# A change to a kernel

A Trainium2 kernel in Tile for eight cores. Each change is traced through the code before it is run; then its result is given, and at the end why.

## The inputs

From the reference program:

~~~python
kernel_name = 'mk_pixart_resid_d1_seqx_r4_f05788'
~~~

The reference program's inputs, by name, type and shape, before any split over the cores:

~~~text
x: bfloat16 [2, 1024, 256]
cond_1024: bfloat16 [2, 256]
ctx_1024: bfloat16 [2, 154, 256]
L0_xcond_q_mu: bfloat16 [1, 1, 256]
L0_xcond_q_logsig: bfloat16 [1, 1, 256]
L0_xcond_lnkv_g: bfloat16 [256]
L0_xcond_lnkv_b: bfloat16 [256]
L0_xcond_lnq_g: bfloat16 [256]
L0_xcond_lnq_b: bfloat16 [256]
L0_xcond_lnm_g: bfloat16 [256]
L0_xcond_lnm_b: bfloat16 [256]
L0_xcond_lnp_g: bfloat16 [256]
L0_xcond_lnp_b: bfloat16 [256]
L0_xcond_wk: bfloat16 [256, 256]
L0_xcond_bk: bfloat16 [256]
L0_xcond_wv: bfloat16 [256, 256]
L0_xcond_bv: bfloat16 [256]
L0_xcond_wq: bfloat16 [256, 256]
L0_xcond_bq: bfloat16 [256]
L0_xcond_wu: bfloat16 [256, 256]
L0_xcond_bu: bfloat16 [256]
L0_xcond_w1: bfloat16 [256, 256]
L0_xcond_b1: bfloat16 [256]
L0_xcond_w2: bfloat16 [256, 256]
L0_xcond_b2: bfloat16 [256]
L0_ffn_gate_w: bfloat16 [32, 256]
L0_ffn_gate_bias: bfloat16 [32]
L0_ffn_w_gate: bfloat16 [32, 128, 256]
L0_ffn_w_up: bfloat16 [32, 128, 256]
L0_ffn_w_down: bfloat16 [32, 256, 128]
L0_ffn_sh_gate: bfloat16 [256, 256]
L0_ffn_sh_up: bfloat16 [256, 256]
L0_ffn_sh_down: bfloat16 [256, 256]
~~~

## The kernel

This version passes the check below.

~~~python
import numpy as np
import concourse.bass as bass
from concourse import mybir
from concourse.masks import make_identity
BF = mybir.dt.bfloat16
F32 = mybir.dt.float32
FR = mybir.dt.float32r
AF = mybir.ActivationFunctionType
OP = mybir.AluOpType
AX = mybir.AxisListType
ALL = [list(range(8))]
NP = 77
LNEXP, GELU = "natural_log_exp_and_others", "gelu_and_others"
def input_shard_spec():
    e = ("core_a", "core_b", "hbm")
    return {
        "x": ("core_a", ("core_b", "hbm"), None),
        "cond_1024": ("core_a", None),
        "ctx_1024": ("core_a", None, None),
        "L0_ffn_w_gate": (e, None, None),
        "L0_ffn_w_up": (e, None, None),
        "L0_ffn_w_down": (e, None, None),
    }
def kernel(tc, ins, outs):
    nc = tc.nc
    V, A, G, T, S = nc.vector, nc.scalar, nc.gpsimd, nc.tensor, nc.sync
    out = outs[0]
    X = lambda n: ins["L0_xcond_" + n].ap()
    W = lambda n: ins["L0_ffn_" + n].ap()
    with tc.sbuf_pool(name="per", bufs=1) as P, tc.sbuf_pool(name="wk", bufs=2) as K, \
            tc.sbuf_pool(name="wk4", bufs=4) as K4, \
            tc.tile_pool(name="dr", bufs=1, space=bass.MemoryType.DRAM) as D, \
            tc.psum_pool(name="ps", bufs=2) as Q:
        every = [P.tile([128, 8, 768], BF, name=f"every{e}") for e in range(4)]
        stx = [P.tile([128, 8, 4], F32, name=f"stx{t}") for t in range(3)]
        yall = [P.tile([128, 8, n], BF, name=f"yall{j}") for j, n in enumerate((256, 256))]
        with tc.collective(replica_groups=ALL, sems=10,
                           shared_outs=[t[:] for t in every + stx + yall]) as cc:
            ET = mybir.EngineType
            with tc.manual_schedule(engines={ET.Activation}):
                with tc.manual_schedule(engines={ET.PE, ET.DVE, ET.Pool}):
                    r = body(tc, nc, V, A, G, T, S, ins, out, X, W, P, K, Q, every, stx, yall, cc)
                    ffn(tc, nc, V, A, G, T, S, out, P, K, K4, D, every, yall, cc, *r)
def body(tc, nc, V, A, G, T, S, ins, out, X, W, P, K, Q, every, stx, yall, cc):
    pid = V.partition_id()
    off = nc.s_assert_le((pid >> 2) << 2, 4)
    def bank(tag, shape, dt=F32):
        return Q.tile(shape, dt, tag=tag, name=tag)
    raw = {}
    def vec(eng, t, i, n):
        eng.dma_start(out=t[i:i + 1, :], in_=X(n).unsqueeze(0))
    def mat(eng, name, src):
        t = P.tile([128, 2, 256], BF, name="raw_" + name)
        eng.dma_start(out=t[:], in_=src.rearrange("(c p) j -> p c j", p=128))
        raw[name] = t
    def bcast(eng, name, src):
        t = P.tile([128, src.shape[-1]], BF, name="bc_" + name)
        eng.dma_start(out=t[:], in_=src.partition_broadcast(128))
        return t
    ctx = P.tile([NP, 2, 256], BF, name="ctx")
    S.dma_start(out=ctx[:], in_=ins["ctx_1024"].ap()[0].rearrange("(p j) d -> p j d", j=2))
    x = P.tile([128, 2, 256], BF, name="x")
    A.dma_start(out=x[:], in_=ins["x"].ap()[0].rearrange("(p j) d -> p j d", j=2))
    VN = [["lnkv_g", "lnkv_b"], ["bk", "bv"], ["lnm_g", "lnm_b", "b1"]]
    vecs = [P.tile([len(v), 256], BF, name=f"vecs{i}") for i, v in enumerate(VN)]
    for i, n in enumerate(VN[0]):
        vec(S, vecs[0], i, n)
    ls_b = bcast(S, "ls", X("q_logsig")[0, 0])
    mat(S, "wk", X("wk"))
    mat(S, "wq", X("wq"))
    mu_b = bcast(S, "mu", X("q_mu")[0, 0])
    for i, n in enumerate(VN[1]):
        vec(S, vecs[1], i, n)
    lq_b = bcast(S, "lq", X("lnq_g"))
    mat(S, "wv", X("wv"))
    mat(S, "wu", X("wu"))
    idf = P.tile([128, 128], F32, name="idf")
    make_identity(nc, idf[:])
    for i, n in enumerate(VN[2]):
        vec(G, vecs[2], i, n)
    rows = P.tile([3, 256], BF, name="rows")
    G.dma_start(out=rows[0:1], in_=X("bu").unsqueeze(0))
    G.dma_start(out=rows[1:2], in_=X("b2").unsqueeze(0))
    G.dma_start(out=rows[2:3], in_=ins["cond_1024"].ap())
    mat(S, "w1", X("w1"))
    mat(S, "w2", X("w2"))
    wnat = P.tile([128, 4, 768], BF, name="wnat")
    S.dma_start(out=wnat[:, :, 0:256], in_=W("w_gate").rearrange("e i h -> i e h"))
    S.dma_start(out=wnat[:, :, 256:512], in_=W("w_up").rearrange("e i h -> i e h"))
    for c in range(2):
        S.dma_start(
            out=wnat[:, :, 512 + c * 128:640 + c * 128],
            in_=W("w_down")[:, c * 128:(c + 1) * 128, :].rearrange("e h i -> h e i"))
    gp_b = bcast(S, "gp", X("lnp_g"))
    bp_b = bcast(S, "bp", X("lnp_b"))
    gwn = P.tile([32, 256], BF, name="gwn")
    S.dma_start(out=gwn[:], in_=W("gate_w"))
    gb_b = bcast(S, "gb", W("gate_bias"))
    mat(S, "shg", W("sh_gate"))
    mat(S, "shu", W("sh_up"))
    mat(S, "shd", W("sh_down"))
    A.preload_act_table_set(LNEXP)
    one77 = P.tile([128, 128], F32, name="one77")
    V.memset(one77[:], 1.0)
    eps77 = P.tile([NP, 128], FR, name="eps77")
    V.tensor_scalar(out=eps77[:], in0=one77[:NP], scalar1=1e-8, scalar2=None, op0=OP.mult)
    mean_r = P.tile([128, 128], FR, name="mean_r")
    V.tensor_scalar(out=mean_r[:], in0=one77[:], scalar1=1.0 / 256, scalar2=None, op0=OP.mult)
    mhalf = P.tile([128, 2], F32, name="mhalf")
    V.memset(mhalf[:], -0.5)
    epst = P.tile([128, 1], F32, name="epst")
    V.memset(epst[:], 1e-5)
    stl = [P.tile([128, 4], F32, name=f"st{t}") for t in range(3)]
    for t in stl:
        V.memset(t[:], 0.0)
    VU = P.tile([NP, 2, 258], FR, name="VU")
    for m in range(2):
        V.tensor_copy(out=VU[:, m, 256:258], in_=one77[:NP, 0:2])
    idb = P.tile([128, 128], BF, name="idb")
    V.tensor_copy(out=idb[:], in_=idf[:])
    sel = P.tile([3, 2], FR, name="sel")
    V.tensor_copy(out=sel[:, 0:1], in_=idf[:3, 0:1])
    V.tensor_tensor(out=sel[:, 1:2], in0=idf[:3, 1:2], in1=idf[:3, 2:3], op=OP.add)
    tie = P.tile([128, 32], F32, name="tie")
    G.iota(tie[:], pattern=[[1, 32]], base=0, channel_multiplier=0, allow_small_or_imprecise_dtypes=True)
    G.tensor_scalar(out=tie[:], in0=tie[:], scalar1=-1e-30, scalar2=None, op0=OP.mult)
    def rsq(src, np_, name, scale=1.0):
        n = src.shape[1]
        l = K.tile([128, n], F32, name=name + "l")
        r = K.tile([128, n], F32, name=name + "r")
        A.activation(out=l[:np_], in_=src, func=AF.Ln, bias=epst[:np_], scale=scale)
        A.activation(out=r[:np_], in_=l[:np_], func=AF.Exp, scale=-0.5)
        return r
    def bn(s, np_, name):
        st = K.tile([128, 6], F32, name=name + "st")
        V.bn_stats(out=st[:np_], in_=s)
        return st
    def agg(st, np_, name):
        mv = K.tile([128, 2], F32, name=name + "mv")
        V.bn_aggr(out=mv[:np_], in_=st[:np_])
        return mv
    def mstat(s, name):
        return agg(bn(s, 128, name), 128, name)
    J = range(2)
    cst = [bn(ctx[:, j], NP, f"lc{j}") for j in J]
    cmv = [agg(cst[j], NP, f"lc{j}") for j in J]
    cr_ = [rsq(cmv[j][:NP, 1:2], NP, f"lc{j}") for j in J]
    E_b = P.tile([128, 256], F32, name="E_b")
    A.activation(out=E_b[:], in_=ls_b[:], func=AF.Exp)
    xst = [bn(x[:, j], 128, f"lx{j}") for j in J]
    zc = [P.tile([NP, 256], F32, name=f"zc{j}") for j in J]
    for j in J:
        V.tensor_scalar(out=zc[j][:], in0=ctx[:, j], scalar1=cmv[j][:NP, 0:1], scalar2=cr_[j][:NP],
                        op0=OP.subtract, op1=OP.mult)
    xmv = [agg(xst[j], 128, f"lx{j}") for j in J]
    xr = [rsq(xmv[j][:, 1:2], 128, f"lx{j}") for j in J]
    wr = {}
    def conv(name):
        t = P.tile([128, 2, 256], FR, name="r_" + name)
        G.tensor_copy(out=t[:], in_=raw[name][:])
        wr[name] = t
    vcol = [P.tile([128, 2, len(v)], F32, name=f"vcol{i}") for i, v in enumerate(VN)]
    def columns(i, tag="O"):
        n = len(VN[i])
        vps = bank(tag, [128, 2, 4], BF)
        for c in range(2):
            T.transpose(vps[:, c, 0:n], vecs[i][:, c * 128:(c + 1) * 128], idb[:n, :n])
        V.tensor_copy(out=vcol[i][:], in_=vps[:, :, 0:n])
    def col(n, c):
        i = [i for i in range(3) if n in VN[i]][0]
        k = VN[i].index(n)
        return vcol[i][:, c, k:k + 1]
    columns(0)
    N2 = 2 * NP
    xps = [bank("B", [128, 2, NP]) for c in range(2)]
    for c in range(2):
        for j in J:
            T.transpose(xps[c][:, j], zc[j][:, c * 128:(c + 1) * 128], idf[:NP, :NP])
    a0 = []
    def scaled(j):
        a = K.tile([128, 256], F32, name=f"a{j}")
        V.scalar_tensor_tensor(out=a[:], in0=x[:, j], scalar=xmv[j][:, 0:1], in1=E_b[:], op0=OP.subtract, op1=OP.mult)
        a0.append(a)
    s = [None, None]
    def slot(j):
        s[j] = K.tile([128, 256], F32, name=f"s{j}")
        V.scalar_tensor_tensor(out=s[j][:], in0=a0[j][:], scalar=xr[j][:], in1=mu_b[:], op0=OP.mult, op1=OP.add)
    scaled(0)
    xinT = P.tile([128, 2, N2], FR, name="xinT")
    V.tensor_scalar(out=xinT[:, 0], in0=xps[0][:].rearrange("p j n -> p (j n)"),
                    scalar1=col("lnkv_g", 0), scalar2=col("lnkv_b", 0), op0=OP.mult, op1=OP.add)
    A.activation(out=xinT[:, 1], in_=xps[1][:].rearrange("p j n -> p (j n)"), func=AF.Identity,
                 scale=col("lnkv_g", 1), bias=col("lnkv_b", 1))
    conv("wk")
    conv("wv")
    conv("wu")
    rowf = P.tile([3, 256], FR, name="rowf")
    G.tensor_copy(out=rowf[:], in_=rows[:])
    scaled(1)
    wqp = bank("C", [128, 2, 256], BF)
    for c in range(2):
        for d in range(2):
            T.transpose(wqp[:, c, d * 128:(d + 1) * 128], raw["wq"][:, d, c * 128:(c + 1) * 128], idb[:])
    columns(1, "A")
    kps = bank("O", [128, 2, N2])
    for o in range(2):
        for c in range(2):
            T.matmul(kps[:, o], lhsT=wr["wk"][:, c, o * 128:(o + 1) * 128], rhs=xinT[:, c],
                     start=(c == 0), stop=(c == 1))
    vT = P.tile([128, 2, N2], FR, name="vT")
    vps = bank("O", [128, 2, N2])
    for o in range(2):
        for c in range(2):
            T.matmul(vps[:, o], lhsT=wr["wv"][:, c, o * 128:(o + 1) * 128], rhs=xinT[:, c],
                     start=(c == 0), stop=(c == 1))
    wqg = P.tile([128, 2, 256], F32, name="wqg")
    wqs = P.tile([128, 2], F32, name="wqs")
    wqT = P.tile([128, 2, 256], FR, name="wqT")
    for c in range(2):
        V.tensor_tensor_reduce(out=wqg[:, c], in0=wqp[:, c], in1=lq_b[:], scale=16.0, scalar=0.0,
                               op0=OP.mult, op1=OP.add, accum_out=wqs[:, c:c + 1])
    V.tensor_scalar(out=wqs[:], in0=wqs[:], scalar1=-1.0 / 256, scalar2=None, op0=OP.mult)
    slot(0)
    kT = P.tile([128, 2, N2], FR, name="kT")
    A.activation(out=kT[:, 0], in_=kps[:, 0], func=AF.Identity, bias=col("bk", 0), scale=1.0)
    V.tensor_scalar(out=kT[:, 1], in0=kps[:, 1], scalar1=col("bk", 1), scalar2=None, op0=OP.add)
    slot(1)
    for c in range(2):
        A.activation(out=wqT[:, c], in_=wqg[:, c], func=AF.Identity, bias=wqs[:, c:c + 1], scale=1.0)
    for o in range(2):
        A.activation(out=vT[:, o], in_=vps[:, o], func=AF.Identity, bias=col("bv", o), scale=1.0)
    class Stage:
        pass
    def stage_a(logits, first=False):
        g = Stage()
        g.Rb = K.tile([128, 256], F32, name="Rb", bufs=1)
        g.sT = [K.tile([128, 2, 128], FR, name=f"sT{j}", bufs=1) for j in J]
        g.mvs = [mstat(s[j][:], f"lq{j}") for j in J]
        sp = [flip(bank, T, s[j], idf) for j in J]
        rr = []
        for j in J:
            A.copy(out=g.sT[j][:], in_=sp[j][:])
            if j == 1:
                logits(g, None)
            rr.append(rsq(g.mvs[j][:, 1:2], 128, f"lq{j}"))
        rp = []
        if not first:
            logits(g, [(0, 0), (0, 1)])
        rp.append(spread(bank, T, rr[0], idf))
        logits(g, [(0, 0), (0, 1)] if first else [(1, 0)])
        rp.append(spread(bank, T, rr[1], idf))
        logits(g, [(1, 0), (1, 1)] if first else [(1, 1)])
        for j in J:
            A.copy(out=g.Rb[:, j * 128:(j + 1) * 128], in_=rp[j][:])
        return g
    Am = P.tile([128, 2, N2], FR, name="Am")
    def amat(g, l):
        if l is not None:
            return
        aps = [bank("C", [128, N2]) for o in range(2)]
        for o in range(2):
            for c in range(2):
                T.matmul(aps[o][:], lhsT=wqT[:, c, o * 128:(o + 1) * 128], rhs=kT[:, c], start=(c == 0), stop=(c == 1))
        V.tensor_copy(out=Am[:, 0], in_=aps[0][:])
        A.copy(out=Am[:, 1], in_=aps[1][:])
        columns(2)
    def center(dst, src, np_, name, eng):
        mv = agg(bn(src, np_, name), np_, name)
        eng.tensor_scalar(out=dst, in0=src, scalar1=mv[:np_, 0:1], scalar2=None, op0=OP.subtract)
    w1g = P.tile([128, 2, 256], FR, name="w1g")
    b1p = P.tile([128, 2], F32, name="b1p")
    w2c = P.tile([128, 2, 256], FR, name="w2c")
    crow = P.tile([3, 256], FR, name="crow")
    w1u = P.tile([128, 2, 256], FR, name="w1u")
    def prep_a():
        V.tensor_copy(out=lmb[:], in_=vcol[2][:, :, 1])
        for c in range(2):
            G.tensor_scalar(out=w1u[:, c], in0=raw["w1"][:, c], scalar1=col("lnm_g", c), scalar2=None, op0=OP.mult)
    lmb = P.tile([128, 2], BF, name="lmb")
    def prep_vu():
        pss = [bank("A", [NP, 256]) for m in range(2)]
        for m in range(2):
            for c in range(2):
                T.matmul(pss[m][:], lhsT=vT[:, c, m * NP:(m + 1) * NP], rhs=wr["wu"][:, c], start=(c == 0), stop=False)
            T.matmul(pss[m][:], lhsT=sel[:, 0:1].to_broadcast([3, NP]), rhs=rowf[:], start=False, stop=True)
        umv = [agg(bn(pss[m][:], NP, f"vu{m}"), NP, f"vu{m}") for m in range(2)]
        for m in range(2):
            V.tensor_scalar(out=umv[m][:NP, 1:2], in0=umv[m][:NP, 0:1], scalar1=-1.0, scalar2=None, op0=OP.mult)
            A.activation(out=VU[:, m, 0:256], in_=pss[m][:], func=AF.Identity, bias=umv[m][:NP, 1:2], scale=1.0)
    mpb = []
    def prep_mid():
        mp = bank("O", [128, 256])
        for c in range(2):
            T.matmul(mp[:], lhsT=mean_r[:], rhs=w1u[:, c], start=(c == 0), stop=(c == 1))
        bps = bank("O", [128, 2])
        for o in range(2):
            for c in range(2):
                T.matmul(bps[:, o:o + 1], lhsT=raw["w1"][:, c, o * 128:(o + 1) * 128], rhs=lmb[:, c:c + 1],
                         start=(c == 0), stop=(c == 1))
        mpb.extend([mp, bps])
    def prep_w1():
        mp, bps = mpb
        for c in range(2):
            V.tensor_tensor(out=w1g[:, c], in0=w1u[:, c], in1=mp[:], op=OP.subtract)
        V.tensor_tensor(out=b1p[:], in0=bps[:], in1=vcol[2][:, :, 2], op=OP.add)
    def prep_w2():
        center(crow[:], rows[:], 3, "cr", G)
        for c in range(2):
            center(w2c[:, c], raw["w2"][:, c], 128, f"w2{c}", G)
    sh = P.tile([128, 3, 2, 256], BF, name="sh")
    gwT = P.tile([128, 2, 32], BF, name="gwT")
    Bx = [P.tile([128, 256], F32, name=f"Bx{j}") for j in range(2)]
    def expert_in(e):
        tp = bank("O" if e > 1 else "B", [128, 768], BF)
        for b in range(6):
            T.transpose(tp[:, b * 128:(b + 1) * 128], wnat[:, e, b * 128:(b + 1) * 128], idb[:])
        return tp
    def expert_out(e, tp):
        mine = P.tile([128, 768], BF, name=f"mine{e}")
        A.copy(out=mine[:], in_=tp[:])
        cc.remote_dma_broadcast_einops(every[e][:], mine[:], remote_sem=cc.sems[e], repeat="R p f -> S p R f")
        cc.wait_inc(cc.sems[e], 16, acquire=[every[e][:]])
    def shared_in(i):
        tp = bank("O", [128, 2, 256], BF)
        for c in range(2):
            for o in range(2):
                T.transpose(tp[:, c, o * 128:(o + 1) * 128], raw[["shg", "shu", "shd"][i]][:, o, c * 128:(c + 1) * 128],
                            idb[:])
        return tp
    def shared_out(i, tp):
        A.copy(out=sh[:, i], in_=tp[:])
    def gate_in():
        gps = bank("O", [128, 2, 32], BF)
        for c in range(2):
            T.transpose(gps[:, c], gwn[:, c * 128:(c + 1) * 128], idb[:32, :32])
        return gps
    def warm(n):
        ps = bank("A", [128, 512])
        for _ in range(n):
            T.matmul(ps[:], lhsT=idb[:], rhs=raw["wk"][:].rearrange("p c j -> p (c j)"), start=True, stop=True)
    def attention():
        for t in range(3):
            nms = []
            lg = [bank("B", [NP, 256]) for m in range(2)]
            def logits(g, l):
                for j, m in l or []:
                    for c in range(2):
                        T.matmul(lg[m][:, j * 128:(j + 1) * 128], lhsT=Am[:, c, m * NP:(m + 1) * NP],
                                 rhs=g.sT[j][:, c], start=(c == 0), stop=(c == 1))
            if t == 0:
                g = stage_a(lambda g, l: amat(g, l) if l is None else logits(g, l), True)
                prep_a()
            else:
                g = stage_a(logits)
            Rb, mvs = g.Rb, g.mvs
            if t == 1:
                for j in J:
                    G.tensor_tensor(out=Bx[j][:], in0=x[:, j], in1=bp_b[:], op=OP.add)
            st = stl[t]
            e = K.tile([NP, 2, 256], FR, name="e", bufs=1)
            ls = K.tile([NP, 2, 256], F32, name="ls", bufs=1)
            nm = K.tile([NP, 2], F32, name="nm")
            for m in range(2):
                V.tensor_tensor_reduce(out=ls[:, m], in0=lg[m][:], in1=Rb[:NP], scale=1.0, scalar=-3.0e38,
                                       op0=OP.mult, op1=OP.max, accum_out=nm[:, m:m + 1])
                V.tensor_scalar(out=st[:NP, m:m + 1], in0=nm[:, m:m + 1], scalar1=-1.0, scalar2=None, op0=OP.mult)
                A.activation(out=e[:, m], in_=ls[:, m], func=AF.Exp, bias=st[:NP, m:m + 1], scale=1.0,
                             accum_out=st[:NP, 2 + m:3 + m])
            if t == 0:
                prep_vu()
                prep_mid()
            cc.remote_dma_broadcast_einops(stx[t][:], st[:], remote_sem=cc.sems[4 + t], repeat="R p f -> S p R f")
            cc.wait_inc(cc.sems[4 + t], 16, acquire=[stx[t][:]])
            up = [bank("C", [128, 258]) for j in J]
            ti = [expert_in(2 * t), expert_in(2 * t + 1)] if t < 2 else [shared_in(0), shared_in(1)]
            for j in J:
                for m in range(2):
                    T.matmul(up[j][:], lhsT=eps77[:], rhs=VU[:, m], start=(m == 0), stop=False)
            if t:
                warm(6)
            for j in J:
                n_ = K.tile([128, 1], F32, name=f"nms{j}")
                V.tensor_scalar(out=n_[:], in0=mvs[j][:, 0:1], scalar1=-1.0, scalar2=None, op0=OP.mult)
                nms.append((n_, mvs[j]))
            if t == 2:
                shared_out(0, ti[0])
            elif t:
                expert_out(2 * t, ti[0])
            grp = stx[t][:NP, bass.ds(off, 4), :]
            d = K.tile([NP, 2, 4], F32, name="d")
            for c in range(2):
                V.tensor_scalar(out=d[:, c], in0=grp[:, :, c], scalar1=st[:NP, c:c + 1], scalar2=-80.0,
                                op0=OP.subtract, op1=OP.max)
            w = K.tile([NP, 2, 4], F32, name="w")
            A.activation(out=w[:], in_=d[:], func=AF.Exp, scale=-1.0)
            if t == 2:
                shared_out(1, ti[1])
                t2 = shared_in(2)
                shared_out(2, t2)
                t3 = gate_in()
                A.copy(out=gwT[:], in_=t3[:])
            else:
                if t == 0:
                    expert_out(0, ti[0])
                expert_out(2 * t + 1, ti[1])
            ws = K.tile([NP, 2, 4], F32, name="ws")
            Ss = K.tile([NP, 2], F32, name="Ss")
            for c in range(2):
                V.scalar_tensor_tensor(out=ws[:, c], in0=w[:, c], scalar=1.0, in1=grp[:, :, 2 + c],
                                       op0=OP.mult, op1=OP.mult, accum_out=Ss[:, c:c + 1])
            V.reciprocal(out=Ss[:], in_=Ss[:])
            fVU = K.tile([NP, 2, 258], FR, name="fVU", bufs=1)
            for m in range(2):
                V.tensor_scalar(out=fVU[:, m], in0=VU[:, m], scalar1=Ss[:, m:m + 1], scalar2=None, op0=OP.mult)
            if t == 0:
                prep_w1()
            for j in J:
                for m in range(2):
                    T.matmul(up[j][:], lhsT=e[:, m, j * 128:(j + 1) * 128], rhs=fVU[:, m], start=False, stop=(m == 1))
            sn, np_, gT = [], [], []
            for j in J:
                rd = K.tile([128, 1], F32, name=f"rd{j}")
                V.reciprocal(out=rd[:], in_=up[j][:, 256:257])
                q = K.tile([128, 256], F32, name=f"sn{j}")
                V.scalar_tensor_tensor(out=q[:], in0=up[j][:, 0:256], scalar=rd[:], in1=s[j][:], op0=OP.mult,
                                       op1=OP.add)
                sn.append(q)
                np_.append(flip(bank, T, q, idf))
            warm(2)
            m2 = K.tile([128, 2], F32, name="m2")
            for j in J:
                jk = K.tile([128, 256], F32, name=f"jk{j}", bufs=1)
                A.activation(out=jk[:], in_=sn[j][:], func=AF.Square, bias=nms[j][0][:], scale=1.0,
                             accum_out=m2[:, j:j + 1])
            A.preload_act_table_set(GELU)
            v2 = K.tile([128, 2], F32, name="v2")
            G.tensor_scalar(out=v2[:], in0=m2[:], scalar1=1.0 / 256, scalar2=1e-5, op0=OP.mult, op1=OP.add)
            rm = K.tile([128, 2], F32, name="rm")
            G.tensor_tensor(out=rm[:], in0=v2[:], in1=mhalf[:], op=OP.pow)
            op = []
            nT = K.tile([128, 2, 256], FR, name="nT", bufs=1)
            for j in J:
                V.tensor_copy(out=nT[:, :, j * 128:(j + 1) * 128], in_=np_[j][:])
            if t == 0:
                prep_w2()
            hp = [bank("B", [128, 256]) for o in range(2)]
            rp = bank("O", [128, 2, 128])
            Rm = K.tile([128, 256], F32, name="Rm", bufs=1)
            for o in range(2):
                for c in range(2):
                    T.matmul(hp[o][:], lhsT=w1g[:, c, o * 128:(o + 1) * 128], rhs=nT[:, c],
                             start=(c == 0), stop=(c == 1))
                if o == 0:
                    for j in J:
                        T.transpose(rp[:, j], rm[:, j:j + 1].to_broadcast([128, 128]), idf[:])
            warm(2)
            A.copy(out=Rm[:], in_=rp[:].rearrange("p j k -> p (j k)"))
            for o in range(2):
                hh = K.tile([128, 256], F32, name="hh")
                V.tensor_tensor(out=hh[:], in0=hp[o][:], in1=Rm[:], op=OP.mult)
                gT.append(K.tile([128, 256], FR, name=f"gT{o}"))
                A.activation(out=gT[o][:], in_=hh[:], func=AF.Gelu, bias=b1p[:, o:o + 1], scale=1.0)
            for j in J:
                op.append(bank("C", [128, 256]))
                T.matmul(op[j][:], lhsT=sel[:, 1:2].to_broadcast([3, 128]), rhs=crow[:], start=True, stop=False)
            A.preload_act_table_set(LNEXP)
            s3, mv3, r3, a = [], [], [], []
            for c in range(2):
                for j in J:
                    T.matmul(op[j][:], lhsT=gT[c][:, j * 128:(j + 1) * 128], rhs=w2c[:, c], start=False, stop=(c == 1))
            warm(7 if t < 2 else 17)
            for j in J:
                s3.append(K.tile([128, 256], F32, name=f"s3{j}"))
                V.scalar_tensor_tensor(out=s3[j][:], in0=sn[j][:], scalar=nms[j][1][:, 0:1], in1=op[j][:],
                                       op0=OP.subtract, op1=OP.add)
                a.append(K.tile([128, 256], F32, name=f"a{j}"))
                G.tensor_tensor(out=a[j][:], in0=s3[j][:], in1=gp_b[:], op=OP.mult)
            mv3.append(mstat(s3[0][:], "lp0"))
            m3 = K.tile([128, 1], F32, name="m3")
            jk = K.tile([128, 256], F32, name="jk1", bufs=1)
            A.activation(out=jk[:], in_=s3[1][:], func=AF.Square, accum_out=m3[:])
            r3.append(rsq(mv3[0][:, 1:2], 128, "lp0"))
            r3.append(rsq(m3[:], 128, "lp1", scale=1.0 / 256))
            for j in J:
                s[j] = K.tile([128, 256], F32, name=f"s{j}")
                V.scalar_tensor_tensor(out=s[j][:], in0=a[j][:], scalar=r3[j][:], in1=(bp_b if t < 2 else Bx[j])[:],
                                       op0=OP.mult, op1=OP.add)
    attention()
    return s, idf, idb, gb_b, tie, sh, gwT, rsq, agg, bn, bank
def ffn(tc, nc, V, A, G, T, S, out, P, K, K4, D, every, yall, cc, s, idf, idb, gb_b, tie, sh, gwT, rsq, agg, bn, bank):
    J = range(2)
    x2 = s
    st = [bn(x2[j][:], 128, f"lh{j}") for j in J]
    mv = K.tile([128, 2, 2], F32, name="lhmv")
    for j in J:
        V.bn_aggr(out=mv[:, j], in_=st[j][:])
    r = rsq(mv[:, :, 1], 128, "lh")
    A.preload_act_table(AF.Silu)
    hT = P.tile([128, 2, 256], BF, name="hT")
    lo = P.tile([128, 2, 256], BF, name="lo")
    tps = []
    for j in J:
        h = K.tile([128, 256], F32, name=f"z{j}", bufs=1)
        V.tensor_scalar(out=h[:], in0=x2[j][:], scalar1=mv[:, j, 0:1], scalar2=r[:, j:j + 1], op0=OP.subtract,
                        op1=OP.mult)
        tp = bank("C", [128, 2, 128])
        for c in range(2):
            T.transpose(tp[:, c], h[:, c * 128:(c + 1) * 128], idf[:])
        tps.append(tp)
    sl = [slice(j * 128, (j + 1) * 128) for j in J]
    V.tensor_copy(out=hT[:, :, sl[0]], in_=tps[0][:])
    A.copy(out=hT[:, :, sl[1]], in_=tps[1][:])
    for j in J:
        V.tensor_tensor(out=lo[:, :, sl[j]], in0=tps[j][:], in1=hT[:, :, sl[j]], op=OP.subtract)
    act = []
    nb = [0]
    def gate_up(wg, wu, dst):
        gps = bank("A", [128, 2, 256])
        ups = bank("BC"[nb[0] % 2], [128, 2, 256])
        nb[0] += 1
        for ps, w in ((gps, wg), (ups, wu)):
            for q in range(2):
                for c in range(2):
                    T.matmul(ps[:, q], lhsT=w(q, c), rhs=hT[:, c], start=(c == 0), stop=(c == 1))
        sg = K4.tile([128, 2, 256], BF, name="sg")
        A.activation(out=sg[:], in_=gps[:], func=AF.Silu)
        return lambda: V.tensor_tensor(out=dst, in0=ups[:], in1=sg[:], op=OP.mult)
    sac = P.tile([128, 2, 256], BF, name="sac")
    mults = [gate_up(lambda q, c: sh[:, 0, c, q * 128:(q + 1) * 128],
                     lambda q, c: sh[:, 1, c, q * 128:(q + 1) * 128], sac[:])]
    rl = bank("O", [128, 2, 32])
    for j in J:
        for i, a in enumerate((hT, lo)):
            for c in range(2):
                T.matmul(rl[:, j], lhsT=a[:, c, sl[j]], rhs=gwT[:, c], start=(i + c == 0), stop=(i + c == 2))
    th = K.tile([128, 64], F32, name="th")
    A.activation(out=th[:], in_=rl[:].rearrange("p j e -> p (j e)"), func=AF.Tanh, scale=0.5)
    mults.pop()()
    steps, cb = route(K, P, V, th, gb_b, tie)
    acts = [P.tile([128, 4, 256], BF, name=f"act{k}") for k in range(8)]
    cB = [P.tile([128, 32, 128], BF, name=f"cB{j}") for j in J]
    scratch = D.tile([64, 128], BF, name="cscr")
    cT = P.tile([64, 128], BF, name="cT")
    def combine(j, k):
        eng = G if j == 1 and k >= 5 else V
        eng.tensor_tensor(out=acts[k][:, :, sl[j]], in0=acts[k][:, :, sl[j]], in1=cB[j][:, 4 * k:4 * k + 4], op=OP.mult)
    for b in range(16):
        k = b // 2
        e0 = 2 * b
        def wsl(base):
            return lambda q, c: every[(e0 + q) % 4][:, (e0 + q) // 4, base + c * 128:base + (c + 1) * 128]
        mults.append(gate_up(wsl(0), wsl(256), acts[k][:, (b % 2) * 2:(b % 2) * 2 + 2]))
        for _ in range(7):
            if steps:
                steps.pop(0)()
        mults.pop(0)()
        if b == 5:
            assert not steps
            cps = bank("O", [64, 128], BF)
            T.transpose(cps[:], cb[:].rearrange("p j e -> p (j e)"), idb[:])
            V.tensor_copy(out=cT[:], in_=cps[:])
            S.dma_start(out=scratch[:], in_=cT[:])
            for j in J:
                S.dma_start(out=cB[j][:].rearrange("p e t -> p (e t)"),
                            in_=scratch[j * 32:(j + 1) * 32, :].rearrange("e t -> (e t)").partition_broadcast(128))
        if b >= 11:
            for k_ in ((0, 1), (2,), (3, 4), (5,), (6,))[b - 11]:
                combine(0, k_)
    combine(0, 7)
    for k in range(8):
        combine(1, k)
    outr = out[:, :, :].flatten_outer_dims().rearrange("(r p j) d -> p r j d", p=128, j=2)
    def finish(j, o, lo_, hi_):
        y = P.tile([128, hi_ - lo_], BF, name=f"y{j}{lo_}")
        V.tensor_tensor(out=y[:], in0=o[:, 0:hi_ - lo_], in1=x2[j][:, lo_:hi_], op=OP.add)
        yy = yall[j][:, :, lo_:hi_]
        sem = cc.sems[7 + j + (lo_ > 0)]
        cc.remote_dma_broadcast_einops(yy, y[:], remote_sem=sem, repeat="R p f -> S p R f")
        cc.wait_inc(sem, 16, acquire=[yy])
        if hi_ == 256:
            S.dma_start(out=outr[:, :, j, :], in_=yall[j][:])
    def down(j, lo_, hi_):
        o = bank("O", [128, 256])
        n = hi_ - lo_
        for q in range(2):
            T.matmul(o[:, 0:n], lhsT=sac[:, q, sl[j]], rhs=sh[:, 2, q, lo_:hi_], start=(q == 0), stop=False)
        for k in range(8):
            for i in range(4):
                e = 4 * k + i
                T.matmul(o[:, 0:n], lhsT=acts[k][:, i, sl[j]], rhs=every[e % 4][:, e // 4, 512 + lo_:512 + hi_],
                         start=False, stop=(e == 31))
        finish(j, o, lo_, hi_)
    down(0, 0, 256)
    down(1, 0, 128)
    down(1, 128, 256)
def flip(bank, T, z, idf):
    tp = bank("A", [128, 2, 128])
    for c in range(2):
        T.transpose(tp[:, c], z[:, c * 128:(c + 1) * 128], idf[:])
    return tp
def spread(bank, T, r, idf):
    rp = bank("O", [128, 128])
    T.transpose(rp[:], r[:, 0:1].to_broadcast([128, 128]), idf[:])
    return rp
def route(K, P, V, th, gb_b, tie):
    J = range(2)
    def t(n, *sh, dt=F32):
        return K.tile([128, *sh], dt, name=n)
    sc, sb, m, sm = t("sc", 64), t("sb", 16, 2, 2), t("gm", 16, 2), t("gsm", 16, 2)
    g1, g2, t8, mk, e8 = t("g1", 16), t("g2", 16), t("t8", 2, 8), t("mk", 2, 8, 4), t("e8", 2, 8)
    w, sw = t("rw", 2, 32), t("sw", 2)
    cb = P.tile([128, 2, 32], BF, name="cb")
    mf = mk[:].rearrange("p j a b -> p j (a b)")
    b2 = [128, 2, 32]
    steps = [
        lambda: V.tensor_scalar(out=sc[:], in0=th[:], scalar1=0.5, scalar2=0.5, op0=OP.mult, op1=OP.add),
        lambda: V.tensor_tensor(out=sb[:].rearrange("p (j a) b c -> p j (a b c)", j=2),
                                in0=sc[:].rearrange("p (j e) -> p j e", j=2),
                                in1=gb_b[:].unsqueeze(1).to_broadcast(b2), op=OP.add),
        lambda: V.tensor_tensor(out=m[:], in0=sb[:, :, :, 0], in1=sb[:, :, :, 1], op=OP.max),
        lambda: V.tensor_tensor(out=sm[:], in0=sb[:, :, :, 0], in1=sb[:, :, :, 1], op=OP.add),
        lambda: V.tensor_tensor(out=g1[:], in0=m[:, :, 0], in1=m[:, :, 1], op=OP.add),
        lambda: V.tensor_tensor(out=g2[:], in0=sm[:, :, 0], in1=sm[:, :, 1], op=OP.max),
        lambda: V.tensor_tensor(out=g1[:], in0=g1[:], in1=g2[:], op=OP.max),
    ]
    for j in J:
        steps.append(lambda j=j: V.max(out=t8[:, j], in_=g1[:, j * 8:(j + 1) * 8]))
    for j in J:
        steps.append(lambda j=j: V.scalar_tensor_tensor(
            out=mk[:, j], in0=g1[:, j * 8:(j + 1) * 8].unsqueeze(2).to_broadcast([128, 8, 4]), scalar=t8[:, j, 3:4],
            in1=sb[:].rearrange("p (j a) b c -> p j a (b c)", j=2)[:, j], op0=OP.is_ge, op1=OP.mult))
    steps.append(lambda: V.tensor_tensor(out=mf, in0=mf, in1=tie[:].unsqueeze(1).to_broadcast(b2), op=OP.add))
    for j in J:
        steps.append(lambda j=j: V.max(out=e8[:, j], in_=mf[:, j]))
    for j in J:
        steps.append(lambda j=j: V.scalar_tensor_tensor(
            out=w[:, j], in0=mf[:, j], scalar=e8[:, j, 7:8], in1=sc[:, j * 32:(j + 1) * 32], op0=OP.is_ge,
            op1=OP.mult, accum_out=sw[:, j:j + 1]))
    steps.append(lambda: V.tensor_scalar(out=sw[:], in0=sw[:], scalar1=1e-20, scalar2=None, op0=OP.add))
    steps.append(lambda: V.reciprocal(out=sw[:], in_=sw[:]))
    for j in J:
        steps.append(lambda j=j: V.tensor_scalar(out=cb[:, j], in0=w[:, j], scalar1=sw[:, j:j + 1], scalar2=2.5,
                                                 op0=OP.mult, op1=OP.mult))
    return steps, cb
~~~

## The check

Each version is built for the chip and then run in the instruction-level simulator with its race detector on. The run must end, and the outputs must be finite and agree with the reference within bounds. A version can fail by a data race, a semaphore race, a deadlock, NaN or inf, wrong values, a read of memory that it has not written, or a refusal by the build. The simulator fills memory that was never written with NaN and refuses most reads of bytes that still belong to an earlier tile. Tile gives a tile its slot at its first write; tiles of one tag take their slots in the order in which the code first writes them, while other ready work may be reordered; a deadlock over slots is found when the kernel is built.

## Change 1, to the kernel above

~~~diff
--- before.py
+++ after.py
@@ -44,6 +44,8 @@
 def body(tc, nc, V, A, G, T, S, ins, out, X, W, P, K, Q, every, stx, yall, cc):
     pid = V.partition_id()
     off = nc.s_assert_le((pid >> 2) << 2, 4)
+    pia = A.partition_id()
+    offa = nc.s_assert_le((pia >> 2) << 2, 4)
     def bank(tag, shape, dt=F32):
         return Q.tile(shape, dt, tag=tag, name=tag)
     raw = {}
@@ -106,8 +108,6 @@
     V.tensor_scalar(out=eps77[:], in0=one77[:NP], scalar1=1e-8, scalar2=None, op0=OP.mult)
     mean_r = P.tile([128, 128], FR, name="mean_r")
     V.tensor_scalar(out=mean_r[:], in0=one77[:], scalar1=1.0 / 256, scalar2=None, op0=OP.mult)
-    mhalf = P.tile([128, 2], F32, name="mhalf")
-    V.memset(mhalf[:], -0.5)
     epst = P.tile([128, 1], F32, name="epst")
     V.memset(epst[:], 1e-5)
     stl = [P.tile([128, 4], F32, name=f"st{t}") for t in range(3)]
@@ -387,12 +387,10 @@
             elif t:
                 expert_out(2 * t, ti[0])
             grp = stx[t][:NP, bass.ds(off, 4), :]
-            d = K.tile([NP, 2, 4], F32, name="d")
+            grpa = stx[t][:NP, bass.ds(offa, 4), :]
+            w = K.tile([NP, 2, 4], F32, name="w")
             for c in range(2):
-                V.tensor_scalar(out=d[:, c], in0=grp[:, :, c], scalar1=st[:NP, c:c + 1], scalar2=-80.0,
-                                op0=OP.subtract, op1=OP.max)
-            w = K.tile([NP, 2, 4], F32, name="w")
-            A.activation(out=w[:], in_=d[:], func=AF.Exp, scale=-1.0)
+                A.activation(out=w[:, c], in_=grpa[:, :, c], func=AF.Exp, scale=-1.0, bias=st[:NP, c:c + 1])
             if t == 2:
                 shared_out(1, ti[1])
                 t2 = shared_in(2)
@@ -406,12 +404,11 @@
             ws = K.tile([NP, 2, 4], F32, name="ws")
             Ss = K.tile([NP, 2], F32, name="Ss")
             for c in range(2):
-                V.scalar_tensor_tensor(out=ws[:, c], in0=w[:, c], scalar=1.0, in1=grp[:, :, 2 + c],
-                                       op0=OP.mult, op1=OP.mult, accum_out=Ss[:, c:c + 1])
-            V.reciprocal(out=Ss[:], in_=Ss[:])
+                V.scalar_tensor_tensor(out=ws[:, c], in0=w[:, c], scalar=1e34, in1=grp[:, :, 2 + c],
+                                       op0=OP.min, op1=OP.mult, accum_out=Ss[:, c:c + 1])
             fVU = K.tile([NP, 2, 258], FR, name="fVU", bufs=1)
             for m in range(2):
-                V.tensor_scalar(out=fVU[:, m], in0=VU[:, m], scalar1=Ss[:, m:m + 1], scalar2=None, op0=OP.mult)
+                V.tensor_scalar(out=fVU[:, m], in0=VU[:, m], scalar1=Ss[:, m:m + 1], scalar2=None, op0=OP.divide)
             if t == 0:
                 prep_w1()
             for j in J:
@@ -419,11 +416,9 @@
                     T.matmul(up[j][:], lhsT=e[:, m, j * 128:(j + 1) * 128], rhs=fVU[:, m], start=False, stop=(m == 1))
             sn, np_, gT = [], [], []
             for j in J:
-                rd = K.tile([128, 1], F32, name=f"rd{j}")
-                V.reciprocal(out=rd[:], in_=up[j][:, 256:257])
                 q = K.tile([128, 256], F32, name=f"sn{j}")
-                V.scalar_tensor_tensor(out=q[:], in0=up[j][:, 0:256], scalar=rd[:], in1=s[j][:], op0=OP.mult,
-                                       op1=OP.add)
+                V.scalar_tensor_tensor(out=q[:], in0=up[j][:, 0:256], scalar=up[j][:, 256:257], in1=s[j][:],
+                                       op0=OP.divide, op1=OP.add)
                 sn.append(q)
                 np_.append(flip(bank, T, q, idf))
             warm(2)
@@ -432,11 +427,8 @@
                 jk = K.tile([128, 256], F32, name=f"jk{j}", bufs=1)
                 A.activation(out=jk[:], in_=sn[j][:], func=AF.Square, bias=nms[j][0][:], scale=1.0,
                              accum_out=m2[:, j:j + 1])
+            rm = rsq(m2[:], 128, "rm", scale=1.0 / 256)
             A.preload_act_table_set(GELU)
-            v2 = K.tile([128, 2], F32, name="v2")
-            G.tensor_scalar(out=v2[:], in0=m2[:], scalar1=1.0 / 256, scalar2=1e-5, op0=OP.mult, op1=OP.add)
-            rm = K.tile([128, 2], F32, name="rm")
-            G.tensor_tensor(out=rm[:], in0=v2[:], in1=mhalf[:], op=OP.pow)
             op = []
             nT = K.tile([128, 2, 256], FR, name="nT", bufs=1)
             for j in J:
@@ -454,7 +446,7 @@
                     for j in J:
                         T.transpose(rp[:, j], rm[:, j:j + 1].to_broadcast([128, 128]), idf[:])
             warm(2)
-            A.copy(out=Rm[:], in_=rp[:].rearrange("p j k -> p (j k)"))
+            V.tensor_copy(out=Rm[:], in_=rp[:].rearrange("p j k -> p (j k)"))
             for o in range(2):
                 hh = K.tile([128, 256], F32, name="hh")
                 V.tensor_tensor(out=hh[:], in0=hp[o][:], in1=Rm[:], op=OP.mult)
~~~

### Trace

**Step 1. The hunks.**
- Hunk 1 adds `pia = A.partition_id()` and `offa`, a register value on the scalar engine. It touches no tile.
- Hunk 2 removes `mhalf` and its memset.
- Hunk 3 removes `d`. `w` is now made by two `A.activation` calls that read `grpa = stx[t][:NP, bass.ds(offa, 4), :]` with bias `st[:NP, c:c + 1]`.
- Hunk 4 caps `w` at 1e34 inside the sum, drops `V.reciprocal` on `Ss`, and makes `fVU` with `OP.divide`.
- Hunk 5 removes `rd`. `q` divides by `up[j][:, 256:257]`, a PSUM scalar.
- Hunk 6 replaces `v2` and `rm` on gpsimd with `rsq(m2[:], 128, "rm", scale=1.0 / 256)`, placed before the GELU preload. The new tags are `rml` and `rmr`, 2 slots each of [128, 2] F32.
- Hunk 7 moves the evacuation of `rp` to `Rm` from scalar to vector. PSUM tag `O` is unchanged.

**Step 2. The new register.** Is `offa` right on every core? For pid 0 to 3, `(pia >> 2) << 2` is 0; for pid 4 to 7 it is 4. `bass.ds(offa, 4)` covers cores 0..3 or 4..7 of the dimension of size 8, so it stays in bounds, and 4 meets the asserted limit. `off` comes from `V.partition_id()` and still serves the vector reads through `grp`; the scalar reads use the value from `A`. Each engine therefore uses its own register, and the expression is identical.

**Step 3. Removed names.** Are `mhalf`, `d`, `rd` or `v2` read later? `mhalf` was read only by the `pow` line, `d` only by the old Exp, `rd` only by the old `q`, and `v2` only by `rm`. All four readers are gone. The new `rm` is the returned `r` tile, read by `T.transpose(rp[:, j], rm[:, j:j + 1]...)`. No semaphore call stood in the removed lines.

**Step 4. The scalar read of `stx`.** What orders the remote data before it? `cc.wait_inc(cc.sems[4 + t], 16, acquire=[stx[t][:]])` names the whole tile as acquired, and it stands earlier in the code. The scalar read is a traced access of that same tile, so it depends on that acquire just as the vector read of columns 2 and 3 does. The three trips use separate tiles `stx0`, `stx1`, `stx2` and sems 4, 5, 6, so no trip reuses a buffer.

All rows read lie in `:NP`. The sender `stl[t]` was zeroed in full and then filled: columns 0, 1 by vector and 2, 3 by the Exp accumulator. Nothing unwritten arrives.

**Step 5. The value of `w`.** `st` column c holds minus the local maximum. Before: d = (−max_r) − (−max_l), floored at −80, then exp(−d). Now: ACTIVATE gives func(scale·in + bias) = exp(−(−max_r) + (−max_l)) = exp(max_r − max_l). The sign and the operands agree. The input is [77, 4] with step 4, and the output `w[:, c]` is [77, 4]. The bias is F32 [77, 1] in SBUF, on the same partitions. Both halves of `w` are written before the vector engine reads them.

**Step 6. The lost floor.** Can Exp overflow? It needs max_r − max_l above about 88. The maxima are taken per context token over 256 queries on each core, all from the same distribution of `x`, so a gap of 88 needs extreme logits. Were it to occur, `op0=OP.min` with 1e34 follows before the product, so the sum is at most 4 · 1e34 · 256, about 1e37, under 3.4e38. An inf would exist only in `w`. On the other side, w of 0 is harmless: the core's own term has w = 1 and a sum of at least 1, so `Ss` is at least 1 and the division is safe. The printed lines do not give the logits' size, which leaves a small residue of doubt about an inf on the way.

**Step 7. The accumulator.** Does `accum_out` still add when op0 is min? `route` uses the same instruction with `op0=OP.is_ge, op1=OP.mult` and treats `sw` as a sum; op1 is mult here in both versions. The reduced quantity is min(w, 1e34)·sum_r, which is as intended.

**Step 8. The divisions.** `fVU` is `VU / Ss`, per partition, [77, 258] over a [77, 1] F32 scalar, which equals the earlier product with the reciprocal. `q` is up/up[256] + s: in0 over the scalar, then plus in1, in the order op0, op1. Is the second PSUM operand legal? The Trainium skill's PSUM page allows one tensor input from PSUM per vector instruction and says pointer scalars do not count; `s[j]` is in SBUF, so only `up[j]` is a PSUM tensor. All operands start at partition 0. Column 256 contains the `eps77` term 1e-8 times ones, summed over 154 rows, so it is positive. The Trainium skill names a DIVIDE operation in the vector ALU; it does not say more about divide as op0 here.

**Step 9. `rsq` on `m2`.** `src.shape[1]` is 2, so `l` and `r` are [128, 2]. Ln(m2/256 + 1e-5), then Exp(−0.5·l), gives (m2/256 + 1e-5)^−0.5, the old `pow`. `epst` is 1e-5 on 128 rows. Which table set is active? LNEXP: the GELU preload follows the call, and at the end of the trip `A.preload_act_table_set(LNEXP)` restores it for the next one. Both Squares precede in scalar order, and Tile carries the same-engine dependency on `m2`. Slots: trip 2 reuses trip 0's `rmr`, whose readers, the two transposes, finished long before.

**Step 10. Does the engine order close a cycle?** Tensor: the o=0 `hp` matmuls need `nT` from vector, then the `rp` transposes need `rm` from scalar. Scalar: Square, Square, Ln, Exp need `sn`, `nms` and `epst` from vector. Vector: both `q`, both `nT` copies, then in trip 0 `prep_w2`'s statistics, then the copy of `rp`, then `hh`. The copy waits for tensor, which waits for scalar, which waits for vector work already issued. No arrow returns. Trip 2 runs the same without `prep_w2`.

**Step 11. PSUM.** `rp` keeps tag `O` with its place in the order, and its one reader is now vector. The next `O` tile that takes its slot waits for that read. `hp` in tag `B` is read by the same engine afterwards. `Rm` F32 [128, 256] is wholly written by the copy before `hh`. Bank sharing between engines within a tile is ordered by Tile, and no bank holds two live tiles.

**Step 12. Forecast.** No certain fault was found. The riskiest new access is the scalar read of `stx[t]` through `offa`, closed by `acquire=[stx[t][:]]` and the register of its own engine. What remains is an overflow of Exp without the floor, then a builder rule on divide or the PSUM scalar. A pass is expected.

Verdict before the run: it passes the check (chance of passing: 86 in 100).

### Result

The version produced NaN or inf.

~~~text
concourse.bass_interp.WorkerFailure: Worker process crashed during simulation: 1 (exit code 1), 2 (exit code 1), 3 (exit code 1), 4 (exit code 1), 5 (exit code 1), 7 (exit code 1), 8 (exit code 1)
Worker 1 raised bass_rust.NonfiniteError: dt.float32@stx0_112_set:R[Activation_tmp_2251][[32, 77], [4, 4]]_acted has 5 nonfinite elements, 1.6233766233766231%
(The other workers' errors are in this exception's `raised`, and on stderr.)
~~~

## Why change 1 failed

Another version passed the same check. Against the failing version (the hunks that bear on the fault; 2 others are left out):

~~~diff
--- before.py
+++ after.py
@@ -387,10 +385,12 @@
             elif t:
                 expert_out(2 * t, ti[0])
             grp = stx[t][:NP, bass.ds(off, 4), :]
-            grpa = stx[t][:NP, bass.ds(offa, 4), :]
+            d = K.tile([NP, 2, 4], F32, name="d")
+            for c in range(2):
+                V.tensor_scalar(out=d[:, c], in0=grp[:, :, c], scalar1=st[:NP, c:c + 1], scalar2=-80.0,
+                                op0=OP.subtract, op1=OP.max)
             w = K.tile([NP, 2, 4], F32, name="w")
-            for c in range(2):
-                A.activation(out=w[:, c], in_=grpa[:, :, c], func=AF.Exp, scale=-1.0, bias=st[:NP, c:c + 1])
+            A.activation(out=w[:], in_=d[:], func=AF.Exp, scale=-1.0)
             if t == 2:
                 shared_out(1, ti[1])
                 t2 = shared_in(2)
@@ -404,11 +404,12 @@
             ws = K.tile([NP, 2, 4], F32, name="ws")
             Ss = K.tile([NP, 2], F32, name="Ss")
             for c in range(2):
-                V.scalar_tensor_tensor(out=ws[:, c], in0=w[:, c], scalar=1e34, in1=grp[:, :, 2 + c],
-                                       op0=OP.min, op1=OP.mult, accum_out=Ss[:, c:c + 1])
+                V.scalar_tensor_tensor(out=ws[:, c], in0=w[:, c], scalar=1.0, in1=grp[:, :, 2 + c],
+                                       op0=OP.mult, op1=OP.mult, accum_out=Ss[:, c:c + 1])
+            V.reciprocal(out=Ss[:], in_=Ss[:])
             fVU = K.tile([NP, 2, 258], FR, name="fVU", bufs=1)
             for m in range(2):
-                V.tensor_scalar(out=fVU[:, m], in0=VU[:, m], scalar1=Ss[:, m:m + 1], scalar2=None, op0=OP.divide)
+                V.tensor_scalar(out=fVU[:, m], in0=VU[:, m], scalar1=Ss[:, m:m + 1], scalar2=None, op0=OP.mult)
             if t == 0:
                 prep_w1()
             for j in J:
~~~

The message names the scalar read of `stx0`, 77 partitions by 4 cores with step 4, and says that its function result has 5 nonfinite elements. That is 5 of 308, or 1.62%. The instruction is `A.activation(out=w[:, c], in_=grpa[:, :, c], func=AF.Exp, scale=-1.0, bias=st[:NP, c:c + 1])` in trip t = 0, for a c that the message does not give.

It computes exp(max_r − max_l). FP32 overflows above about 88.7, so for some tokens another core's maximum exceeds the local one by more than that. Before the change, `op1=OP.max` with `scalar2=-80.0` held the exponent to at most 80, and exp(80) is about 5.5e34. The new `scalar=1e34` with `op0=OP.min` comes only in the next vector instruction. The deciding rule is the check's: inf on the way fails, and the message shows that an activation's own result is tested.

Restoring `d` with its floor before Exp removes the overflow. The returned product, with scalar 1.0, no longer needs a cap.

On a chip an infinite `w` would be cut to 1e34 before the product, the sum stays near 1e37 at most, and `fVU` becomes nearly zero as with the floor (not run). On a chip the infinite `w` harms nothing in the printed code; only the checker objects to it.

The trace in hindsight. Step 6 reached the right instruction and the right threshold, then let it go: "a gap of 88 needs extreme logits". The equality of distributions across cores was assumed; it bounds no gap between maxima. "An inf would exist only in `w`" was treated as a residue, although the check refuses an inf at that very place. The printed code pointed the other way twice: the passing kernel paid for a floor at −80 before Exp, and the change itself added a 1e34 cap after it, which is useful only if `w` can become that large. The arithmetic on the sum, 4 · 1e34 · 256, holds but concerns the wrong instruction.

Step 12 called the scalar read of `stx[t]` the riskiest new access, put this overflow first among what remained, and still forecast a pass. Worker 1 stopped in trip 0 before `fVU` and `q`, so its message says nothing for or against the division forms of step 8. No printed hunk touches the `rsq` form of `rm` in step 9 or the vector copy to `Rm` in step 11, but two hunks are left out, so the print does not settle whether both stand in the version that passed.

To carry over. When a change moves a clamp from an Exp's input to a later instruction, check whether the Exp's own result can exceed the FP32 range, since this check tests that intermediate value. A new cap downstream is evidence that overflow is expected.
